# A change to a kernel

A Trainium2 kernel in Tile. Each change is traced through the code before it is run; then its result is given, and at the end why.

## The inputs

From the reference program:

~~~python
kernel_name = 'mk_adj_seq_d2_adj_512_4fa527'
~~~

The reference program's inputs, by name, type and shape:

~~~text
x: float32 [2708, 512]
adj: int32 [2708, 2708]
L0_gnn_Wq: float32 [512, 512]
L0_gnn_bq: float32 [512]
L0_gnn_Wk: float32 [512, 512]
L0_gnn_bk: float32 [512]
L0_gnn_Wv: float32 [512, 512]
L0_gnn_bv: float32 [512]
L0_gnn_Wo: float32 [512, 512]
L0_gnn_bo: float32 [512]
L0_gnn_W1: float32 [2048, 512]
L0_gnn_b1: float32 [2048]
L0_gnn_W2: float32 [512, 2048]
L0_gnn_b2: float32 [512]
L0_gnn_ln1_g: float32 [512]
L0_gnn_ln1_b: float32 [512]
L0_gnn_ln2_g: float32 [512]
L0_gnn_ln2_b: float32 [512]
L1_gnn_Wq: float32 [512, 512]
L1_gnn_bq: float32 [512]
L1_gnn_Wk: float32 [512, 512]
L1_gnn_bk: float32 [512]
L1_gnn_Wv: float32 [512, 512]
L1_gnn_bv: float32 [512]
L1_gnn_Wo: float32 [512, 512]
L1_gnn_bo: float32 [512]
L1_gnn_W1: float32 [2048, 512]
L1_gnn_b1: float32 [2048]
L1_gnn_W2: float32 [512, 2048]
L1_gnn_b2: float32 [512]
L1_gnn_ln1_g: float32 [512]
L1_gnn_ln1_b: float32 [512]
L1_gnn_ln2_g: float32 [512]
L1_gnn_ln2_b: float32 [512]
~~~

## The kernel

This version passes the check below. Parts that the changes do not touch are left out, as marked.

~~~python
from contextlib import ExitStack
import concourse.bass as bass
import concourse.tile as tile
from concourse import mybir
from concourse.masks import make_identity
from concourse._compat import with_exitstack
F32 = mybir.dt.float32
I32 = mybir.dt.int32
U16 = mybir.dt.uint16
BF16 = mybir.dt.bfloat16
AF = mybir.ActivationFunctionType
ALU = mybir.AluOpType
AX = mybir.AxisListType
PSUM = bass.MemoryType.PSUM
DRAM = bass.MemoryType.DRAM
P = 128
DM = 512
NH = 8
DK = DM // NH
FF = 2048
NC = DM // P
NP = NH // 2
NFC = FF // P
TB = 512
KB = 512
EPS = 1e-5
NEG = -1.0e9
LOWEST = -3.0e38
SAFE = 60.0
LIST = 24
SEG = 247
Q4 = 32
CAPS = (22, 14, 13, 12, 12, 11, 11, 10, 10, 9, 9, 9, 9, 8, 8, 8, 7, 7, 7, 6, 5, 3)
SLOTS = 2
QB = 3
LAG = 3
KVB = 5
CXB = 3
AHEAD = 10
XB, XBS = 256, 11
LEAD = 1.2
QT = 16
OWN = 5
WARM = 7
LISTS = (4, 7, 9, 12, 13, 14, 15, 17, 18, 19)
EARLY = 3
PACES = (
    (0.0,) * 4 + (0.85,) * 8 + (0.0,) * 2 + (0.8,) * 2,
# ... lines 49 to 54 stand in the diff
    (0.0,) * 2 + (0.6,) * 3 + (1.2,) * 4 + (0.6,) * 2 + (0.0,) * 2 + (0.8,) * 3,
    (0.0,) * 2 + (0.82,) * 9 + (0.0,) * 2 + (1.0,) * 3,
)
@with_exitstack
def by_rows(ctx: ExitStack, tc: tile.TileContext, x, xT, adj, layers, out):
    nc = tc.nc
    N = x.shape[0]
    NT = (N + P - 1) // P
    NKB = (N + KB - 1) // KB
    blocks = [(b, min(TB, N - b)) for b in range(0, N, TB)]
    const = ctx.enter_context(tc.tile_pool(name="const", bufs=1))
    big = ctx.enter_context(tc.tile_pool(name="big", bufs=1))
    dram = ctx.enter_context(tc.tile_pool(name="dram", bufs=1, space=DRAM))
    ident = const.tile([P, P], F32, name="ident")
    make_identity(nc, ident)
    mhalf = const.tile([P, 1], F32, name="mhalf")
    nc.gpsimd.memset(mhalf, -0.5)
    qT_d = dram.tile([DM, N], F32, name="qT_d")
    cT_d = dram.tile([DM, N], F32, name="cT_d")
    x1_d = dram.tile([N, DM], F32, name="x1_d")
    x1T_d = dram.tile([DM, N], F32, name="x1T_d")
    def chunked(ap):
        return ap.rearrange("(c p) n -> p c n", p=P)
    def spread(pool, vec, name):
        t = pool.tile([P, DM], F32, name=name)
        nc.sync.dma_start(out=t, in_=vec.to_broadcast([P, DM]))
        return t
    def project(w, srcT):
        kT = big.tile([P, NP, N], F32, tag="kT", name="kT")
        v = big.tile([P, NT, DM], F32, tag="v", name="v")
        with tc.tile_pool(name="pw", bufs=1) as pw, tc.tile_pool(
            name="px", bufs=3
        ) as px, tc.tile_pool(name="pp", bufs=4, space=PSUM) as pp:
            xs = {}
            def load(i):
                b, bw = blocks[i]
                xs[i] = px.tile([P, NC, TB], F32, tag="xg", name="xg")
                nc.sync.dma_start(out=xs[i][:, :, :bw], in_=chunked(srcT)[:, :, b : b + bw])
            load(0)
            wt = {}
            for n in ("Wk", "Wq", "Wv"):
                wt[n] = pw.tile([P, NC, DM], F32, tag=n, name=n)
                nc.sync.dma_start(out=wt[n], in_=chunked(w[n]))
            bk = pw.tile([P, NC], F32, name="bk")
            nc.sync.dma_start(out=bk, in_=w["bk"])
            bq = pw.tile([P, NC], F32, name="bq")
            nc.sync.dma_start(out=bq, in_=w["bq"])
            bv = spread(pw, w["bv"], "bv")
            for i, (b, bw) in enumerate(blocks):
                if i + 1 < len(blocks):
                    load(i + 1)
                xg = xs.pop(i)
                for m in range(NC):
                    ps = pp.tile([P, TB], F32, tag="ps", name="ps")
                    for c in range(NC):
                        nc.tensor.matmul(
                            ps[:, :bw],
                            wt["Wk"][:, c, m * P : (m + 1) * P],
                            xg[:, c, :bw],
                            start=(c == 0),
                            stop=(c == NC - 1),
                        )
                    nc.scalar.activation(
                        kT[:, m, b : b + bw], ps[:, :bw], AF.Identity, bias=bk[:, m : m + 1]
                    )
                qs = px.tile([P, NC, TB], F32, tag="qs", name="qs", bufs=2)
                for m in range(NC):
                    ps = pp.tile([P, TB], F32, tag="ps", name="ps")
                    for c in range(NC):
                        nc.tensor.matmul(
                            ps[:, :bw],
                            wt["Wq"][:, c, m * P : (m + 1) * P],
                            xg[:, c, :bw],
                            start=(c == 0),
                            stop=(c == NC - 1),
                        )
                    nc.vector.tensor_scalar(
                        qs[:, m, :bw], ps[:, :bw], bq[:, m : m + 1], DK**-0.5, ALU.add, ALU.mult
                    )
                nc.sync.dma_start(out=chunked(qT_d)[:, :, b : b + bw], in_=qs[:, :, :bw])
# ... lines 135 to 287 left out
    def feed_forward(w, src, dst, dstT):
        w1 = big.tile([P, NC, FF], F32, tag="kT", name="w1")
        w2 = big.tile([P, NFC, DM], F32, tag="v", name="w2")
        with tc.tile_pool(name="fw", bufs=1) as fw, tc.tile_pool(
# ... lines 292 to 296 left out
        ) as ps_t, tc.tile_pool(name="ps_f", bufs=3, space=PSUM) as ps_f:
# ... lines 298 to 325 left out
            g2 = spread(fw, w["ln2_g"], "g2")
# ... lines 327 to 391 left out
            def finish(i, hs, fts):
# ... lines 393 to 396 left out
                for n, t0 in enumerate(range(0, bw, P)):
# ... lines 398 to 409 left out
                    norm(z, r, g2, e2)
# ... lines 411 to 434 left out
def by_edges(ctx: ExitStack, tc: tile.TileContext, x, xT, adj, layers, out, redo):
# ... lines 436 to 454 left out
    dn = ctx.enter_context(tc.tile_pool(name="dn", bufs=2))
    ps_a = ctx.enter_context(tc.tile_pool(name="ps_a", bufs=1, space=PSUM))
# ... lines 457 to 469 left out
    at = None
# ... lines 471 to 495 left out
    def matrix(w, name, tag, by=None):
# ... lines 497 to 509 left out
    def given_columns(w, by=nc.sync):
# ... lines 511 to 529 left out
    def row_of(line, name, scale=None):
# ... lines 531 to 567 left out
    def lists_of(pa):
# ... lines 569 to 607 left out
        by = pa.tile([P, LIST], F32, tag="by", name="by", bufs=1)
# ... lines 609 to 723 left out
            at = pa.tile([P, NT], F32, tag="at", name="at", bufs=1)
# ... lines 725 to 786 left out
        def inverted(parts):
            to = ps_a.tile([P, DM], F32, tag="a0", name="to")
# ... lines 789 to 807 left out
    def first(w, meanwhile):
        xg = []
        def load(by=nc.sync):
# ... lines 811 to 816 left out
            for a in range(0, bw, step):
# ... lines 818 to 820 left out
                yield
# ... lines 822 to 829 left out
        next(halves)
# ... lines 831 to 838 left out
        done, before = 0, None
# ... lines 840 to 878 left out
    def first_queries(bq, wq, parts, inverted, pa, tokens, last_keys, meanwhile):
# ... lines 880 to 896 left out
        for t in range(NT):
# ... lines 898 to 901 left out
            if t == 2:
# ... lines 903 to 905 left out
                at = ctx.enter_context(tc.tile_pool(name="at", bufs=2))
# ... lines 907 to 913 left out
                next(ahead)
# ... lines 915 to 1096 left out
    def loads(n):
        ready = []
        for g, s0, c in (chunk for g in order for chunk in chunks_of(g)):
# ... lines 1100 to 1114 left out
            if len(ready) > EARLY:
                yield ready.pop(0)
        yield from ready
# ... lines 1118 to 1134 left out
    class Norm:
        def __init__(self, z, r, gain, junk):
            self.z, self.r, self.gain, self.junk = z, r, gain, junk
        def total(self, one, other):
            r = self.r
            su = small.tile([P, 1], F32, tag="zsum", name="zsum", bufs=2)
            nc.vector.tensor_tensor_reduce(
                out=self.z[:r],
                in0=one,
                in1=other,
                scale=1.0,
                scalar=0.0,
                op0=ALU.add,
                op1=ALU.add,
                accum_out=su[:r],
            )
            self.nm = small.tile([P, 1], F32, tag="nm", name="nm", bufs=2)
            nc.vector.tensor_scalar(self.nm[:r], su[:r], -1.0 / DM, None, ALU.mult)
            return self
        def squares(self):
            r = self.r
            self.sq = small.tile([P, 1], F32, tag="sq", name="sq", bufs=2)
            nc.scalar.activation(
                self.junk[:r], self.z[:r], AF.Square, bias=self.nm[:r], accum_out=self.sq[:r]
            )
        def centred(self):
            r, z, nm = self.r, self.z, self.nm
            va = small.tile([P, 1], F32, tag="va", name="va")
            nc.gpsimd.tensor_scalar(va[:r], self.sq[:r], 1.0 / DM, EPS, ALU.mult, ALU.add)
            self.rd = small.tile([P, 1], F32, tag="rd", name="rd")
            nc.gpsimd.tensor_tensor(self.rd[:r], va[:r], mhalf[:r], ALU.pow)
            nc.vector.scalar_tensor_tensor(
                z[:r], z[:r], nm[:r], self.gain[:r], ALU.add, ALU.mult
            )
        def scaled(self):
            r, z = self.r, self.z
            nc.scalar.activation(z[:r], z[:r], AF.Copy, scale=self.rd[:r])
# ... lines 1172 to 1184 left out
    class Layer:
# ... lines 1186 to 1201 left out
        def load_w1(self, j, by=nc.sync):
# ... lines 1203 to 1207 left out
        def load_w2(self, j, by=nc.sync):
# ... lines 1209 to 1220 left out
        def load_second(self, part, temp):
# ... lines 1222 to 1230 left out
            self.g2 = row(w, "ln2_g")
# ... lines 1232 to 1257 left out
        def queries(self, tiles):
            zTs = []
            for i in range(len(tiles) + 1):
# ... lines 1261 to 1264 left out
                yield
# ... lines 1266 to 1268 left out
            yield
# ... lines 1270 to 1293 left out
        def attended(self, block, got, xbs=None, soon=False):
# ... lines 1295 to 1303 left out
            yield
            if block == blocks[0]:
                turn(block[1])
                yield
            for i, xb in enumerate(xbs):
# ... lines 1309 to 1320 left out
                else:
                    norms.append(Norm(h, r, self.g1, xb).total(parts[-1], last))
# ... lines 1323 to 1327 left out
                yield
            for one in norms:
                one.centred()
            yield
            for one in norms:
                one.scaled()
            yield hs
# ... lines 1335 to 1342 left out
        def feed_forward(self, block, hs, hT):
# ... lines 1344 to 1383 left out
            for f in range(NFC):
# ... lines 1385 to 1408 left out
                yield None
# ... lines 1410 to 1420 left out
            for g, a, h in zip(block, accs, hs):
# ... lines 1422 to 1436 left out
                else:
                    zs.append(Norm(z, r, self.g2, a).total(a[:r], h[:r]))
                    continue
                norm(z, r, self.g2, self.e2 if apart else None, st)
# ... lines 1441 to 1443 left out
            yield zs
# ... lines 1445 to 1475 left out
        def feed_forward_by_seven(self, k, block, hs, hT):
            J, W = NFC // 2 - 1, 2 * P
            L, R = slice(0, W), slice(W, DM)
            a0 = a1 = None
            c0, c1 = (ps_s.tile([P, DM], F32, tag=f"c{i}", name=f"c{i}") for i in range(2))
            fts = []
            base = 3 * J * (k - FORMED - 1)
            def sums(j):
                f0, f1 = fts[2 * j], fts[2 * j + 1]
                s = self.sums[j % 2]
                nc.vector.tensor_tensor(s[:, 0], f1[:, P:], f0[:, P:], ALU.add)
                nc.vector.tensor_tensor(f0[:, P:], f0[:, :P], f0[:, P:], ALU.subtract)
                nc.vector.tensor_tensor(s[:, 1], s[:, 0], f0[:, :P], ALU.subtract)
                nc.vector.tensor_tensor(s[:, 2], f1[:, :P], s[:, 1], ALU.subtract)
            def products(j):
                nonlocal a0, a1
                if j == 0:
                    a0, a1 = (
                        ps_a.tile([P, DM], F32, tag=f"a{i}", name=f"a{i}") for i in range(2)
                    )
                f0, f1, w, s = fts[2 * j], fts[2 * j + 1], self.w2[j], self.sums[j % 2]
                t2, t3, t4 = self.slots
                first, last = j == 0, j == J - 1
                for to, left, right, start, stop in (
                    (a1[:, L], f1[:, P:], t4, first, last),
                    (c0[:, R], s[:, 1], t2, first, False),
                    (c1[:, L], f0[:, P:], t3, first, False),
                    (c0[:, L], f0[:, :P], w[:, 0, L], False, last),
                    (a0[:, L], f1[:, :P], w[:, 1, L], first, False),
                    (c1[:, R], s[:, 0], w[:, 0, R], False, last),
                    (a0[:, R], s[:, 2], w[:, 1, R], False, last),
                ):
                    nc.tensor.matmul(to, left, right, start=start, stop=stop)
                self.ask_forms(base + min(3 * j + 6, 3 * J + 3 * (k < NB - 2)))
                if k == NB - 2:
                    self.form_back(j)
            self.ask_forms(base + 3)
            for f in range(NFC):
                j = f // 2
                pf = ps_f.tile([P, DM], F32, tag="f", name="pf")
                for c in range(NC):
                    nc.tensor.matmul(
                        pf[:, :W],
                        self.w1[j][:, c, f % 2 * P : f % 2 * P + P],
                        hT[:, c, :],
                        start=(c == 0),
                        stop=(c == NC - 1),
                    )
                if f % 6 < 4:
                    ft = dn.tile([P, W], F32, tag="ft", name="ft", bufs=4)
                else:
                    ft = self.more_fts[f % 2]
                nc.scalar.activation(ft, pf[:, :W], AF.Relu, bias=self.b1[:, f : f + 1])
                fts.append(ft)
                if f % 2 == 0 and j > 0:
                    sums(j - 1)
                yield None
                if f % 2 and j > 1:
                    products(j - 2)
            for i in range(2):
                f, w = 2 * J + i, self.w2[J]
                nc.tensor.matmul(a0, fts[f][:, :P], w[:, i, :], start=False, stop=False)
            for cols in (L, R):
                for i in range(2):
                    f, w = 2 * J + i, self.w2[J]
                    nc.tensor.matmul(
                        a1[:, cols],
                        fts[f][:, P:],
                        w[:, i, cols],
                        start=False,
                        stop=False,
                    )
            products(J - 1)
            zA, zB = hs
            u2 = dn.tile([P, W], F32, tag="ft", name="u2", bufs=4)
            u34 = dn.tile([P, DM], F32, tag="row", name="u34", bufs=3)
            def twice(t):
                return t.unsqueeze(1).to_broadcast([P, 2, W])
            def pair(t):
                return t.rearrange("p (two n) -> p two n", two=2)
            nc.scalar.copy(u2, c0[:, L])
            nc.vector.tensor_tensor(zA[:, L], u2, zA[:, L], ALU.add)
            nc.vector.tensor_tensor(u2, c0[:, R], u2, ALU.add)
            nc.vector.tensor_tensor(pair(u34), pair(c1), twice(u2), ALU.add)
# ... lines 1560 to 1566 stand in the diff
                yield
            for one in norms:
                one.centred()
            yield
            for one in norms:
                one.scaled()
            yield
            if self.n < NL - 1:
                return
            for one in norms:
                added_row(one.z, one.r, self.e2)
            yield
            for g, one in zip(block, norms):
                put(out, ident_i[: one.r, g : g + 1], one.z[: one.r], "out")
            yield
        def keys_values(self, block, zs):
            n = self.n + 1
            kvs = at.tile([P, SLOTS, 2 * DM], F32, tag="kv", name="kvs", bufs=KVB)
            zTs = []
            def turn(i):
                g, z = block[i], zs[i]
                r = size(g)
                zT = dn.tile([P, NC, P], F32, tag="cT", name="zT", bufs=3)
                if r < P:
                    nc.gpsimd.memset(zT, 0.0)
                flip(z, r, zT[:, :, :r], self.e2c)
                zTs.append(zT)
            turn(0)
            if block != blocks[-1]:
                turn(1)
            yield
            for i, (g, z) in enumerate(zip(block, zs)):
                r, zT = size(g), zTs[i]
                kv = kvs[:, i, :]
                k = project(lambda c: zT[:, c, :r], r, self.kv[0], "k")
                nc.vector.tensor_tensor(kv[:r, :DM], k[:r], self.bk[:r], ALU.add)
                plus_rest(kv[:r, :DM], k, r)
                if len(zTs) == 1:
                    turn(1)
                v = project(lambda c: zT[:, c, :r], r, self.kv[1], "v")
                nc.scalar.copy(kv[:r, DM:], v[:r])
                plus_rest(kv[:r, DM:], v, r)
                nc.sync.dma_start(out=zT_d[n][g], in_=zT)
                added_row(z, r, self.e2)
                yield
            for i, g in enumerate(block):
                r = size(g)
# ... lines 1614 to 1619 stand in the diff
            yield
    now = Layer(0, layers[0])
    blocks = [(20, 19), (18, 17), (8, 9), (7, 10), (6, 11), (5, 12)]
    blocks += [(4, 13), (3, 14), (2, 15), (1, 16), (NT - 1, 0)]
    NB = len(blocks)
    order = [g for block in blocks for g in block]
    def attend(n, got):
        peak = small.tile([P, NT], F32, tag="peak", name="peak", bufs=1)
        nc.vector.memset(peak, 0.0)
        loaded = loads(n)
        steps = []
        for g in order:
            cuts = chunks_of(g)
            steps += [(g, s0, c, i, i + 1 == len(cuts)) for i, (_, s0, c) in enumerate(cuts)]
            if g == order[1]:
                steps += [None] * 3
        steps += [None] * 3
        kv = next(loaded)
        yield 0.0
        q, later = asked(n, order[0]), None
        done = [None] * 3
        for k, step in enumerate(steps):
            if step:
                g, s0, c, i, last = step
                if i == 0:
                    while q is None:
                        q = asked(n, g)
                        if q is None:
                            yield None
                    t, q = Tile(g, q), None
                if k > 0:
                    kv = next(loaded)
                t.weights(kv, s0, c)
                if q is None and g != order[-1]:
                    q, later = later or asked(n, order[order.index(g) + 1]), None
                if g == order[-3] and i == 2:
                    later = asked(n, order[-1])
                done.append((t, kv, s0, c, last))
            else:
                done.append(None)
            t3, t2, t1 = done[-4:-1]
            if t1:
                t1[0].weigh(*t1[1:4])
            if t2 and t2[-1]:
                t2[0].sums(peak)
            if t3 and t3[-1]:
                got[t3[0].g] = t3[0].divided()
            yield c / SLOTS if step else 0.2
        nc.vector.tensor_reduce(flags[:, 4 + n : 5 + n], peak, AX.X, ALU.max)
        nc.vector.tensor_scalar(
            flags[:, 4 + n : 5 + n], flags[:, 4 + n : 5 + n], SAFE, None, ALU.is_le
        )
    def settled():
        held = small.tile([P, 1], F32, tag="held", name="held", bufs=1)
        nc.vector.tensor_reduce(held, flags, AX.X, ALU.min)
        yield
        pr = ps.tile([P, DM], F32, tag="g", name="pr")
        nc.tensor.matmul(pr[:1, :1], ones[:, :1], held, start=True, stop=True)
        nc.vector.tensor_scalar(redo, pr[:1, :1], P - 0.5, None, ALU.is_lt)
        yield
        yield nc.values_load(redo[0:1, 0:1], min_val=0, max_val=1)
    credit = 0.0
    def advance(more):
        nonlocal credit
        if not more:
            return
        credit = min(credit + more, 1.5)
        while credit > 0 and len(got) < CXB:
            cost = next(ahead, None)
            if cost is None:
                break
            credit -= cost
    def until(g):
        while g not in got:
            next(ahead)
    got = {}
    ahead = attend(0, got)
    early = {}
    def beside_keys(t):
        if t == NT - 3:
# ... lines 1700 to 1702 left out
    def beside_queries(t):
# ... lines 1704 to 1714 left out
            early[0] = now.residuals(blocks[0])
        if t == NT - 8:
            until(blocks[0][0])
            early[0] = now.attended(blocks[0], got, early[0], True)
            next(early[0])
        if t == NT - 7:
            until(blocks[0][1])
            next(early[0])
            for _ in blocks[0]:
                next(early[0])
        if t == NT - 2:
            *_, early[0] = early[0]
            early[0] = early[0], now.turned(blocks[0], early[0])
    def temp():
        return dn.tile([P, DM], F32, tag="h", name="temp", bufs=4)
    first_queries(*first(layers[0], beside_keys), beside_queries)
    behind, pool = None, []
    for n in range(NL):
        last = n == NL - 1
        nxt = None if last else Layer(n + 1, layers[n + 1])
        if n > 0:
            streamed = now.queries(order[10:16])
            got = {}
            ahead = attend(n, got)
            for _ in range(2):
                now.query(*pool.pop(0))
            next(ahead)
            both = now.two(order[8:10])
            pool += [(g, both[:, i]) for i, g in enumerate(order[8:10])]
            next(streamed)
            now.stores = nc.scalar
            while pool:
                if len(pool) < 5:
                    advance(0.65)
                now.query(*pool.pop(0))
            for i, _ in enumerate(streamed):
                if i == 1:
                    both = now.two(order[16:18])
                if i == 4:
                    now.stores = nc.sync
                if len(got) < 2 or i < 3:
                    advance(0.65)
            until(blocks[0][0])
            early[n] = now.attended(blocks[0], got, None, True)
            next(early[n])
            now.query(order[16], both[:, 0])
            until(blocks[0][1])
            next(early[n])
            for _ in blocks[0]:
                next(early[n])
            streamed = now.queries(order[18 : 2 * AHEAD])
            next(streamed)
            now.query(order[17], both[:, 1])
            advance(0.6)
            next(streamed)
            advance(0.6)
            *_, hs = early[n]
            early[n] = hs, now.turned(blocks[0], hs)
            asking = now.queries(blocks[AHEAD])
            next(asking)
            finish(streamed)
            now.apart = False
            now.load_w2(NFC // 2 - 1)
        hs, hT = early[n]
        projecting = xbs = tail = None
        for k, block in enumerate(blocks):
            more = k + 1 < NB
            if k or n == 0:
                asking = iter(())
            if n > 0 and 0 < k < NB - AHEAD:
                asking = now.queries(blocks[k + AHEAD])
            seven = n == 0 and FORMED < k < NB - 1
            if n == 0 and k == FORMED:
                now.prepared()
            if n == 0 and k in (FORMED + 1, NB - 1):
                places_of_psum(3 - seven, seven)
            if seven:
                working = now.feed_forward_by_seven(k, block, hs, hT)
            else:
                working = now.feed_forward(block, hs, hT)
# ... lines 1795 to 1806 stand in the diff
                if more and n == 0 and f == 8 + 2 * (k == 0):
                    for g, xb in zip(blocks[k + 1], xbs):
                        added_row(xb, size(g), now.bo)
                soon = k + n == 0
                if more and f == 10 + 2 * soon:
                    until(blocks[k + 1][0])
                    projecting = now.attended(blocks[k + 1], got, xbs, soon)
                    xbs = None
                    next(projecting)
                if more and f == 11 + 2 * soon:
                    until(blocks[k + 1][1])
                    next(projecting)
                if more and (f == 12 or f == 13) and not soon:
                    next(projecting)
                if more and f == 14:
                    *_, hs_next = projecting
                if more and f == NFC - 1:
                    finish(asking)
                    hT = now.turned(blocks[k + 1], hs_next)
                advance((PACE7 if seven else (PACE if k else PACES)[n])[f])
                if f in (0, 3, 7, 9) and (f or k):
                    next(asking, None)
                if k == 0 and len(now.w1) < NFC // 2 and f % 2 == 0:
                    now.load_w1(len(now.w1), nc.scalar)
                    now.load_w2(len(now.w2), nc.scalar)
                if n > 0 and (k, f) == (0, 2):
                    now.load_second(1, temp)
                if n == 0 and k == FORMED and f in FORMS:
                    now.form(FORMS.index(f))
                if last and not more and f == 8:
                    checked()
                if last and not more and f == 10:
                    settling = settled()
                if last and not more and f in (10, 12, 14):
                    again = next(settling)
                if not more and f == 0:
                    finish(ahead)
                if not last:
                    if (k, f) == (0, 9):
                        now.load_next()
                    if (k, f) == (0, 12):
                        now.kv = [matrix(nxt.w, "Wk", "wk", nc.scalar)]
                    if (k, f) == (0, 13):
                        now.kv.append(matrix(nxt.w, "Wv", "wv", nc.scalar))
                    if (k, f) == (1, 0):
                        now.settle()
                        short = lined(now.cols, nc.sync)
                    if (k, f) == (NB - 1, 0):
                        places.clear()
                        now.wq = matrix(nxt.w, "Wq", "wq")
                    if (k, f) == (1, 2):
                        now.bk = row_of(short[0], "bk")
                        nxt.bq = row_of(short[1], "bq", DK**-0.5)
                if not last and not more:
                    if f % 2:
                        nxt.load_w1(f // 2)
                        if f > 2:
# ... lines 1864 to 1874 stand in the diff
                zs = [one.z for one in zs] if more else zs
                behind = now.keys_values(block, zs)
            if more:
                hs = hs_next
        if not last:
            nxt.wq = now.wq
            for _ in range(2):
                nxt.query(*pool.pop(0))
                if len(pool) % 2:
                    next(behind)
            nxt.kept()
            for g in order[:2]:
                own[g] = asked(n + 1, g)
            finish(behind)
            behind = None
            now = nxt
    return again
def gnn_transformer(tc: tile.TileContext, x, xT, adj, layers, out):
    nc = tc.nc
    with tc.tile_pool(name="result", bufs=1) as result:
        redo = result.tile([1, 1], I32, name="redo")
        again = by_edges(tc, x, xT, adj, layers, out, redo)
        with tc.If(again > 0):
            by_rows(tc, x, xT, adj, layers, out)
_MATRICES = ("Wq", "Wk", "Wv", "Wo", "W1", "W2")
_COLUMNS = ("bq", "bk", "b1")
_ROWS = ("bv", "bo", "b2", "ln1_g", "ln1_b", "ln2_g", "ln2_b")
def kernel(**inputs):
    import numpy as _np
    import concourse.bacc as _bacc
    import concourse.tile as _tile
    from concourse import mybir as _mybir
    from concourse.bass_utils import run_bass_kernel_spmd as _run
    nc = _bacc.Bacc("TRN2", target_bir_lowering=False, num_devices=1)
    arrays = {}
    def given(name, a):
        a = _np.ascontiguousarray(a)
        arrays[name] = a
        return nc.dram_tensor(name, a.shape, _mybir.dt.from_np(a.dtype), kind="ExternalInput").ap()
    x = _np.asarray(inputs["x"])
    xa, xTa = given("in_x", x), given("in_xT", x.T)
    adj = given("in_adj", _np.asarray(inputs["adj"]))
    layers = []
    for n in range(2):
        w = {}
        for k in _MATRICES:
            w[k] = given(f"in_{n}_{k}", _np.asarray(inputs[f"L{n}_gnn_{k}"]).T)
        for k in _COLUMNS:
            w[k] = given(f"in_{n}_{k}", _np.asarray(inputs[f"L{n}_gnn_{k}"]).reshape(-1, 128).T)
        for k in _ROWS:
            w[k] = given(f"in_{n}_{k}", _np.asarray(inputs[f"L{n}_gnn_{k}"]).reshape(1, -1))
        layers.append(w)
    out = nc.dram_tensor("out_0", x.shape, _mybir.dt.float32, kind="ExternalOutput").ap()
    with _tile.TileContext(nc) as tc:
        gnn_transformer(tc, xa, xTa, adj, layers, out)
    r = _run(nc, [arrays], core_ids=[0])
    return r.results[0]["out_0"]
~~~

## The check

Each version is built for the chip and then run in the instruction-level simulator with its race detector on. The run must end, and the outputs must be finite and agree with the reference within bounds. A version can fail by a data race, a semaphore race, a deadlock, NaN or inf, wrong values, a read of memory that it has not written, or a refusal by the build. The simulator fills memory that was never written with NaN and refuses most reads of bytes that still belong to an earlier tile. Tile gives a tile its slot at its first write; tiles of one tag take their slots in the order in which the code first writes them, while other ready work may be reordered; a deadlock over slots is found when the kernel is built.

## Change 1, to the kernel above

~~~diff
--- before.py
+++ after.py
@@ -49,6 +49,7 @@
     (0.75,) * 11 + (0.0,) * 2 + (0.9,) * 3,
 )
 PACE7 = (0.0,) * 4 + (0.6,) + (1.3,) * 4 + (0.6,) * 2 + (0.0,) * 2 + (0.5, 0.8, 2.4)
+TAILS = ((0, 1, 5, 6), (3, 4, 5, 6), (0, 1, 2, 3, 5, 8))
 FORMED = 1
 FORMS = (3, 5, 7, 9, 11, 13, 15)
 PACE = (
@@ -1560,7 +1561,7 @@
             nc.vector.tensor_tensor(zB[:, R], c1[:, R], zB[:, R], ALU.add)
             nc.vector.tensor_tensor(zA[:, R], u34[:, R], zA[:, R], ALU.add)
             nc.vector.tensor_tensor(pair(zB), pair(zB), twice(u34[:, L]), ALU.add)
-            yield [Norm(z, P, self.g2, a).total(a, z) for z, a in ((zA, a0), (zB, a1))]
+            yield [Norm(z, P, self.g2, u34).total(a, z) for z, a in ((zA, a0), (zB, a1))]
         def ended(self, block, norms):
             for one in norms:
                 one.squares()
@@ -1614,6 +1615,7 @@
                 written[n].append(
                     put(kv_d[n], ident_i[:r, g : g + 1], kvs[:r, i, :], f"kv{n}")
                 )
+            yield
             for g, z in zip(block, zs):
                 r = size(g)
                 nc.sync.dma_start(out=xb_d[n][g * P : g * P + r, :], in_=z[:r])
@@ -1795,12 +1797,14 @@
             for f, zs in enumerate(working):
                 if f == NFC:
                     break
-                if f == 2:
+                if f == (11 if k + n == 0 else 2):
                     for g, h in zip(block, hs):
                         added_row(h, size(g), now.e1b2)
-                if tail and f in (0, 1, 2, 3, 5, 8):
+                if tail and f in TAILS[n + (n + k > 1)]:
                     next(tail, None)
-                if f in (5, 6, 7, 8) and behind:
+                if n == 0 and f in (7, 8, 9, 10) and behind:
+                    next(behind)
+                if n == 0 and f == 11 and behind:
                     next(behind)
                 if more and n == 0 and f == 5 + 2 * (k == 0):
                     xbs = now.residuals(blocks[k + 1])
@@ -1864,11 +1868,11 @@
                             nxt.load_w2(f // 2 - 1)
                     if f == 6:
                         nxt.load_first()
-                    if f == 9:
+                    if f == 12:
                         nxt.load_second(0, temp)
-                    if f == 13:
+                    if f == 15:
                         nxt.settle()
-                    if f == 10:
+                    if f == 12:
                         pool += nxt.preloaded(order[:8], temp)
             tail = now.ended(block, zs) if more else None
             if not last:
~~~

### Trace

1. Hunks in order.
 - `TAILS`: a new constant with three tuples of trip numbers.
 - `Norm(z, P, self.g2, u34)`: the junk of `squares` in the seven-product path moves from PSUM `a0`/`a1` to `u34` (pool `dn`, tag `row`, 3 slots).
 - `keys_values`: one more `yield` between the `kv_d` stores and the `xb_d` stores.
 - `added_row(h, ..., now.e1b2)`: moves to f=11 for k=n=0 only.
 - `tail`: trips are chosen by `TAILS[n + (n + k > 1)]`.
 - `behind`: trips 5..8 become 7..10 plus 11, under `n == 0`.
 - Last block of layer 0: `load_second` goes 9→12, `settle` 13→15, `preloaded` 10→12.

2. Index of `TAILS`.
 - n=0: k=0 and k=1 give 0; k≥2 gives 1.
 - n=1: k=0 gives 1+0=1; k≥1 gives 2.
 - No index passes 2. `projecting = xbs = tail = None` precedes each layer's block loop, so the k=0 entries are never used.

3. Number of tail resumptions. In layer 0, `ended` gives `squares`, `squares`, `centred`, `scaled`, then returns: four working resumptions, and both layer-0 tuples hold four trips. In layer 1 there are two more, `added_row` and the output `put`; the third tuple holds six, unchanged. Does any stage stay undone? No: `scaled` runs at f=6 in layer 0.

4. Does `behind` still read `z` after it is scaled? `turn(0)` calls `flip(z, r, ...)` on the first resumption, now f=7. The scaling is traced at f=6 (k=1: 0,1,5,6; k≥2: 3,4,5,6), so the flip sees the scaled rows. Had the old trips 5..8 stayed with the new tails, the flip would have come too early; they moved together.

5. Number of `behind` resumptions. The yields now are: after the turns; after i=0; after i=1; after the `kv_d` puts; after the `xb_d` stores. That is five, and the trips 7, 8, 9, 10, 11 are five, so `next(behind)` meets no exhausted generator. `behind` is set only under `if not last`, so `n == 0` drops nothing. The last block's generator takes a few `next` calls beside the pool and then `finish(behind)`, which runs the rest.

6. `u34` as junk. Shape [P, 512] F32 in SBUF, written by `nc.scalar.activation(self.junk[:r], ...)` with r=P: a legal ScalarE destination. Its values were last read by `zA[:, R], u34[:, R]` and `twice(u34[:, L])`, both traced before the Norm. Both norms write the same junk, and nobody reads it after. Tile orders these accesses, as they are on one tracked tile.

7. Can `u34` now starve tag `row`? It lives from the end of block k to f=4 of block k+1. `residuals(blocks[k + 1])`, whose tag stands in left-out lines, is called at f=5 when k>0, after both squares. `advance` has pace 0.0 in trips 0..3 of `PACE7`, and at f=4 comes after `next(tail)`. In the last block `finish(ahead)` at f=0 only drains attention. No printed line writes three newer `row` tiles before f=4, and the next `u34` comes at that block's end.

8. PSUM `a0`/`a1`. For seven blocks they are freed after `total`, which is earlier than before. But block k=1 is not seven: its norms, `Norm(z, r, self.g2, a)`, keep PSUM junk, and its squares now run in block 2 at f=3 and 4 instead of 0 and 1. Could block 2 write the accumulators before then? `products(0)` runs after the yield of f=5 (`f % 2 and j > 1`, j=2), so `a0`, `a1`, `c0` and `c1` are all first written after the squares in code order. `places_of_psum` at k=2 already preceded these squares when they stood at f=0. Its body is left out.
 For k=1, the squares of block 0 stay at f=0 and 1, as before.

9. Small tags `nm`, `sq`, `zsum`, 2 slots each. A block's norms hold `nm` and `sq` until `centred` at f=5. The next Norms of this class are in `attended`, whose totals come at f=11 and 12, and those centre before the f=16 totals. Two live norms at a time fit two slots.

10. Tag `h`, 4 slots: block k's `hs` take two, block k-1's `z` take two until the `xb_d` DMA, now at f=11. Who writes the next `h`? `Norm(h, ...).total` in `attended`. For k≥1 `projecting` starts at f=10 and yields before its loop; the first total comes at f=11, and the `behind` line stands above it in the same trip. So the releasing DMA is traced ahead of the new write. The k=0 block has no `behind`.

11. Tag `cT`, 3 slots: the two `zT` tiles are written at f=7, and read by the projections and by `zT_d` stores at f=8 and 9. The attention turns begin at f=10, after those readers. That closes the overlap the later trips might have made.

12. Tag `kv`, 5 slots: `kvs` is first written at f=8 and stored at f=10. Between them `advance` adds 1.3+0.6 of credit in seven blocks, where the old interval f=6 to f=8 had 1.3+1.3. Fewer loads now fall inside the hold. For its slot, each load inside the hold waits for an older tile's `weigh`, which does not need that load, so no cycle forms.

13. `temp` tiles in the last block: `load_second` at f=12 precedes `preloaded` in the same trip, and `settle` follows at f=15; the old order 9, 10, 13 is the same. The `z` slots are freed by f=11 DMAs, before f=12. `order[:8]` lies in blocks 0..3, stored long before. `settle` still runs before `nxt.query` and `nxt.kept`. The bodies are left out, but their relative order is unchanged.

14. `added_row` of `e1b2` at f=11 of block 0: the residual `hs` is consumed by `Norm(...).total(a[:r], h[:r])` after the loop over `NFC`=16, and `hT` was turned before block 0 began. The sum still includes it.

15. Weighing: no printed line gives a wrong order. The riskiest new access is the PSUM junk of block 1's squares at f=3 and 4 of block 2; it is closed by `if f % 2 and j > 1: products(j - 2)`, which puts the first accumulator write after f=5. What remains is slot use in left-out code. The forecast is a pass.

Verdict before the run: it passes the check (chance of passing: 83 in 100).

### Result

The version passed the check. It also gave the right result on a Trainium2 chip.

## Why change 1 passed

A near version deadlocked:

~~~text
DeadlockException: Deadlock detected!
Tile a1_2490 (needed by I-2492, InstMatmult from kernel.py::1362) is waiting for a slot of tag 'a1' (without tag= or offset=, a tile's tag is its name) of pool 'ps_a' (bufs=1); all of that tag's slots are held by a1_1954.
If the tiles on a line above must be live at the same time, raise bufs= for their tag or give some of them another tag.
  line 1931, in kernel: with _tile.TileContext(nc) as tc:
~~~

From that version to this one:

~~~diff
--- before.py
+++ after.py
@@ -50,4 +50,5 @@
 )
 PACE7 = (0.0,) * 4 + (0.6,) + (1.3,) * 4 + (0.6,) * 2 + (0.0,) * 2 + (0.5, 0.8, 2.4)
+TAILS = ((0, 1, 5, 6), (3, 4, 5, 6), (0, 1, 2, 3, 5, 8))
 FORMED = 1
 FORMS = (3, 5, 7, 9, 11, 13, 15)
@@ -1561,5 +1562,5 @@
             nc.vector.tensor_tensor(zA[:, R], u34[:, R], zA[:, R], ALU.add)
             nc.vector.tensor_tensor(pair(zB), pair(zB), twice(u34[:, L]), ALU.add)
-            yield [Norm(z, P, self.g2, a).total(a, z) for z, a in ((zA, a0), (zB, a1))]
+            yield [Norm(z, P, self.g2, u34).total(a, z) for z, a in ((zA, a0), (zB, a1))]
         def ended(self, block, norms):
             for one in norms:
@@ -1800,5 +1801,5 @@
                     for g, h in zip(block, hs):
                         added_row(h, size(g), now.e1b2)
-                if tail and f in ((0, 1, 2, 3, 5, 8) if n else (3, 4, 5, 6)):
+                if tail and f in TAILS[n + (n + k > 1)]:
                     next(tail, None)
                 if n == 0 and f in (7, 8, 9, 10) and behind:
~~~

It holds because no layer-0 block needs an accumulator bank while an earlier block's squares still owe it a write. The near run died on `a1_2490` waiting for tag `a1` of `ps_a`, `bufs=1`, held by `a1_1954`. That version resumed `ended` at `(3, 4, 5, 6)` in every layer-0 block and gave `squares` the accumulator itself as junk, so the old `a1` was still to be written at f=4.

A seven-product block tolerates this: `if f % 2 and j > 1` puts `products(0)` after the f=5 yield. In layer 0 the plain `feed_forward` serves k=0, k=1 and the last block. Its first `a1` matmul is not printed, but the message's line 1362 falls in the left-out lines 1344 to 1383 of that method, and the message shows that it came too soon. The pair is likely blocks 0 and 1, the first such case; the message names no block.

Two changes repair it. `TAILS[n + (n + k > 1)]` gives k=1 the trips `(0, 1, 5, 6)`, which put block 0's squares back at f=0 and 1. `Norm(z, P, self.g2, u34)` ends the accumulators' use at `total`, so the last block, whose predecessor is a seven-product one, may keep squares at f=3 and 4. The rule, one slot and a holder not yet released, comes from the message.

The trace in hindsight. The forecast was right. Step 8 decided it, with step 2's index: block 1's squares precede `products(0)`, seven-product accumulators are free after `total`, and block 0's squares "stay at f=0 and 1". One detail is false, without effect on the verdict: step 5 gives the last block's generator "a few `next` calls", but the printed loop of two pops makes only one before `finish(behind)`, since `len(pool) % 2` holds for one of the two. The emphasis was off: block 2 was named riskiest, while the near message points to a plain block, whose early `a1` write the trace did not discuss; step 8 left open why k=1 needs its own tuple. Steps 7, 10, 11, 12 and 13 rested partly on left-out bodies (`residuals`, the tag of `hs`, the attention's `cT` use, `loads`, `preloaded`). The pass settles those slot doubts for this build, as well as `places_of_psum`; the chip run also gave right values.

To carry over. When deferred work that uses a single-slot PSUM accumulator as scratch is moved to later trips, compare its trip with the next block's first accumulator write for each kind of block, including the first and last. Moving the scratch to another tile ends the hold at the last real read.
